# A change to a kernel

A Trainium2 kernel in raw Bass. Each change is traced through the code before it is run; then its result is given, and at the end why.

## The inputs

The reference program's inputs, by name, type and shape:

~~~text
L0_attn_x: float32 [1, 2048, 128]
L0_attn_Wq: float32 [128, 128]
L0_attn_bq: float32 [128]
L0_attn_Wk: float32 [128, 128]
L0_attn_bk: float32 [128]
L0_attn_Wv: float32 [128, 128]
L0_attn_bv: float32 [128]
L0_attn_q_conv: float32 [128, 4]
L0_attn_k_conv: float32 [128, 4]
L0_attn_v_conv: float32 [128, 4]
L0_attn_Wa: float32 [128, 16]
L0_attn_ba: float32 [16]
L0_attn_Wb: float32 [128, 16]
L0_attn_bb: float32 [16]
L0_attn_Wg: float32 [128, 128]
L0_attn_bg: float32 [128]
L0_attn_gn_scale: float32 [128]
L0_attn_gn_bias: float32 [128]
L0_attn_Wo: float32 [128, 128]
L0_attn_bo: float32 [128]
L0_ffn_Wr1: float32 [128, 64]
L0_ffn_br1: float32 [64]
L0_ffn_ln_scale: float32 [64]
L0_ffn_ln_bias: float32 [64]
L0_ffn_Wr2: float32 [64, 8]
L0_ffn_br2: float32 [8]
L0_ffn_W1: float32 [8, 128, 1024]
L0_ffn_b1: float32 [8, 1024]
L0_ffn_W2: float32 [8, 512, 128]
L0_ffn_b2: float32 [8, 128]
L1_attn_ln1_scale: float32 [128]
L1_attn_ln1_bias: float32 [128]
L1_attn_Wq: float32 [128, 16, 8]
L1_attn_bq: float32 [16, 8]
L1_attn_Wk: float32 [128, 16, 8]
L1_attn_bk: float32 [16, 8]
L1_attn_Wv: float32 [128, 16, 8]
L1_attn_bv: float32 [16, 8]
L1_attn_Wo: float32 [16, 8, 128]
L1_attn_bo: float32 [128]
L1_attn_ln2_scale: float32 [128]
L1_attn_ln2_bias: float32 [128]
L1_attn_W1: float32 [128, 512]
L1_attn_b1: float32 [512]
L1_attn_W2: float32 [512, 128]
L1_attn_b2: float32 [128]
L1_ffn_Win: float32 [128, 64]
L1_ffn_bin_: float32 [64]
L1_ffn_W1: float32 [64, 16]
L1_ffn_b1: float32 [64, 16]
L1_ffn_W2: float32 [64, 16]
L1_ffn_b2: float32 [64]
L1_ffn_Wout: float32 [64, 128]
L1_ffn_bout: float32 [128]
L2_attn_wq: float32 [128, 128]
L2_attn_wk: float32 [128, 128]
L2_attn_wv: float32 [128, 128]
L2_attn_wgq: float32 [128, 64]
L2_attn_wgk: float32 [128, 64]
L2_attn_wgv: float32 [128, 64]
L2_attn_r_out_w: float32 [64, 128]
L2_attn_gate_local_w: float32 [16, 8]
L2_attn_gate_remote_w: float32 [16, 8]
L2_attn_w_out: float32 [128, 128]
L2_ffn_W_r: float32 [128, 128]
L2_ffn_W_k: float32 [128, 128]
L2_ffn_W_v: float32 [128, 128]
L2_ffn_mu_r: float32 [128]
L2_ffn_mu_k: float32 [128]
L3_attn_Wq: float32 [128, 1024]
L3_attn_Wkv: float32 [128, 2048]
L3_attn_Wo: float32 [1024, 128]
L3_attn_bo: float32 [128]
L3_ffn_attn_nw: float32 [128]
L3_ffn_attn_nb: float32 [128]
L3_ffn_wg: float32 [128, 8]
L3_ffn_inter_w: float32 [8, 128, 512]
L3_ffn_inter_b: float32 [8, 512]
L3_ffn_output_w: float32 [8, 512, 128]
L3_ffn_output_b: float32 [8, 128]
L3_ffn_res_inter_w: float32 [128, 512]
L3_ffn_res_inter_b: float32 [512]
L3_ffn_res_output_w: float32 [512, 128]
L3_ffn_res_output_b: float32 [128]
L3_ffn_res_coef: float32 [128, 2]
~~~

## The kernel

This version passes the check below. Parts that the changes do not touch are left out, as marked.

~~~python
import math
from contextlib import ExitStack, contextmanager
import concourse.bass as bass
from concourse import mybir
F32 = mybir.dt.float32
ALU = mybir.AluOpType
ACT = mybir.ActivationFunctionType
AX = mybir.AxisListType
ds = bass.ds
P = 128
TOK = 2048
CH = 512
NCH = TOK // CH
NT = TOK // P
HEADS, HD = 16, 8
LN_EPS = 1e-5
class Named:
    pass
def sbuf(nc, name, shape):
    return nc.sbuf_tensor(f"{name}_{nc.next_id()}", shape, F32)
def psum(nc, name, shape):
    return nc.psum_tensor(f"{name}_{nc.next_id()}", shape, F32)
def cs(c):
    return slice(c * CH, (c + 1) * CH)
@contextmanager
def stage(nc, *signals):
    sems = [nc.alloc_semaphore(f"{name}_{nc.next_id()}") for name in signals]
    with nc.Block() as block:
        yield (block, *sems)
    nc.clear_and_free_semaphores(sems)
    nc.all_engine_barrier()
# ... lines 32 to 45 left out
    for name, rows in VECTORS.items():
# ... lines 47 to 51 left out
def constants(nc, m, inp, alloc, x_dram):
    at, tiles = row_of_vectors()
    m.at = at
    m.ident = alloc("ident", [P, P])
# ... lines 56 to 61 left out
    m.ones = alloc("ones", [P, P])
    m.cols = alloc("cols", [P, tiles * P])
    m.col = lambda name, i=0, n=P: m.cols[0:n, at[name] + i:at[name] + i + 1]
    with ExitStack() as own:
        rows = own.enter_context(sbuf(nc, "vector_rows", [P, tiles, P]))
        turned = own.enter_context(psum(nc, "vectors_turned", [P, tiles, CH]))
        with stage(nc, "rows_zeroed", "ones_set", "shaped", "rows_loaded", "vectors_turned", "cols_ready",
# ... lines 69 to 71 left out
            def _(pool):
# ... lines 73 to 84 left out
                pool.affine_select(out=blocks, in_=blocks, compare_op=ALU.is_ge, fill=0.0, base=0,
                                   pattern=[[-HD, HEADS], [0, HD]], channel_multiplier=1).then_inc(shaped, 1)
                pool.wait_ge(shaped, 3)
                pool.affine_select(out=blocks, in_=blocks, compare_op=ALU.is_ge, fill=0.0, base=HD - 1,
                                   pattern=[[HD, HEADS], [0, HD]], channel_multiplier=-1).then_inc(shaped, 1)
                pool.affine_select(out=m.hdiv[:], in_=m.hdiv[:], compare_op=ALU.is_ge, fill=0.0, base=0,
                                   pattern=[[-32, 4]], channel_multiplier=1).then_inc(shaped, 1)
                pool.wait_ge(shaped, 5)
                pool.affine_select(out=m.hdiv[:], in_=m.hdiv[:], compare_op=ALU.is_ge, fill=0.0, base=31,
                                   pattern=[[32, 4]], channel_multiplier=-1).then_inc(shaped, 1)
            def load(eng, names):
                for name in names:
                    tile, r = divmod(at[name], P)
                    src = inp[name]
                    if len(src.shape) == 2:
                        src = src.rearrange("a b -> (a b)")
# ... lines 101 to 104 left out
            def _(sp):
                sp.dma_start(m.xn[:].rearrange("p (n f) -> p n f", f=P), x_dram.rearrange("b (n p) f -> p (b n) f", p=P)).then_inc(x_loaded, 16)
                sp.wait_ge(rows_zeroed, 1)
                load(sp, list(VECTORS)[0::2])
                sp.wait_ge(x_loaded, 16)
            @block.scalar
            def _(act):
                act.wait_ge(rows_zeroed, 1)
                load(act, list(VECTORS)[1::2])
            @block.vector
            def _(dve):
                dve.memset(rows[:], 0.0).then_inc(rows_zeroed, 1)
                for t in range(tiles):
                    dve.wait_ge(vectors_turned, t + 1)
                    dve.tensor_copy(m.cols[:, t * P:(t + 1) * P], turned[:, t, 0:P]).then_inc(cols_ready, 1)
                dve.wait_ge(shaped, 6)
                dve.tensor_reduce(m.hmod[:], m.head_ones[:].rearrange("p (g i d) -> p i g d", g=4, i=4)[:, :, :, 0],
                                  AX.X, ALU.max).then_inc(cols_ready, 1)
                dve.tensor_reduce(m.eye8[:], m.ident[:].rearrange("p (h e) -> p e h", e=HD),
                                  AX.X, ALU.max).then_inc(cols_ready, 1)
            @block.tensor
            def _(pe):
                pe.wait_ge(shaped, 6)
                pe.wait_ge(rows_loaded, 16 * len(VECTORS))
                for t in range(tiles):
                    pe.transpose(turned[:, t, 0:P], rows[:, t, :], m.ident[:]).then_inc(vectors_turned, 1)
def turn_in(nc, m):
    with ExitStack() as own:
        ps = own.enter_context(psum(nc, "x_turned", [P, NCH, CH]))
        with stage(nc, "x_turned", "xT_ready") as (block, x_turned, xT_ready):
            @block.tensor
            def _(pe):
                for n in range(NT):
                    c, k = divmod(n, CH // P)
                    pe.transpose(ps[:, c, k * P:(k + 1) * P], m.xn[:, n * P:(n + 1) * P], m.ident[:]).then_inc(x_turned, 1)
            @block.vector
            def _(dve):
# ... lines 142 to 148 stand in the diff
        with stage(nc, "y_turned", "y_copied", "y_stored") as (block, y_turned, y_copied, y_stored):
            @block.tensor
            def _(pe):
                for n in range(NT):
                    c, k = divmod(n, CH // P)
# ... lines 154 to 168 stand in the diff
    w = slice(0, width)
    with ExitStack() as own:
        mean = own.enter_context(psum(nc, "ln_mean", [P, NCH, CH]))
        var = own.enter_context(psum(nc, "ln_var", [P, NCH, CH]))
        cen = own.enter_context(sbuf(nc, "ln_centered", [P, TOK]))
        work = own.enter_context(sbuf(nc, "ln_work", [P, TOK]))
        epst = own.enter_context(sbuf(nc, "ln_eps", [P, 1]))
        with stage(nc, "eps_set", "mean_ready", "centered", "squared", "var_ready", "logged", "inverted", "normed",
                   "scaled", "activated", "loaded") as (
                block, eps_set, mean_ready, centered, squared, var_ready, logged, inverted, normed, scaled, activated,
                loaded):
            @block.sync
            def _(sp):
                for tile, source in loads:
                    sp.dma_start(tile, source).then_inc(loaded, 16)
                if loads:
                    sp.wait_ge(loaded, 16 * len(loads))
            @block.tensor
            def _(pe):
                for c in range(NCH):
                    pe.matmul(mean[w, c, :], m.mean_w[w, w], src[w, cs(c)], start=True, stop=True).then_inc(mean_ready, 1)
                for c in range(NCH):
                    pe.wait_ge(squared, c + 1)
                    pe.matmul(var[w, c, :], m.mean_w[w, w], work[w, cs(c)], start=True, stop=True).then_inc(var_ready, 1)
# ... lines 193 to 226 left out
        def _(sp):
            for dst, src in loads[0::2]:
                sp.dma_start(dst, src).then_inc(loaded, 16)
            sp.wait_ge(loaded, 16 * len(loads))
        @block.scalar
        def _(act):
            for dst, src in loads[1::2]:
                act.dma_start(dst, src).then_inc(loaded, 16)
# ... lines 235 to 237 left out
    sb = lambda name, shape: own.enter_context(sbuf(nc, name, shape))
# ... lines 239 to 248 left out
def l0_project(nc, m, r, w):
    with ExitStack() as own:
        sb = lambda name, shape: own.enter_context(sbuf(nc, name, shape))
# ... lines 252 to 255 left out
        ps = own.enter_context(psum(nc, "proj", [P, 2, 4, CH]))
        tmp = sb("tmp", [P, TOK])
        sq = sb("sq", [P, 2, TOK])
        norm_eps = sb("norm_eps", [P, 1])
        QKV = ((r.q, "L0_attn_bq"), (r.k, "L0_attn_bk"), (r.bv, "L0_attn_bv"))
# ... lines 261 to 370 left out
def l0_join(nc, m, r):
    GJ = 8
    NG = NSEG // GJ
    with ExitStack() as own:
        sb = lambda name, shape: own.enter_context(sbuf(nc, name, shape))
# ... lines 376 to 378 left out
        add = own.enter_context(psum(nc, "o_carried", [P, NCH, CH]))
        Zj = r.Z[:].rearrange("p k (e j) -> p k j e", e=HD)
        WIDE = [P, GJ, HEADS, HD]
        hb = m.head_ones[:].rearrange("p (h e) -> p h e", e=HD).unsqueeze(1).to_broadcast(WIDE)
        blocks = lambda x: x.rearrange("p j (h e) -> p j h e", e=HD)
        wide = lambda x: x.unsqueeze(2).to_broadcast(WIDE)
# ... lines 385 to 448 left out
        sb = lambda name, shape: own.enter_context(sbuf(nc, name, shape))
# ... lines 450 to 453 left out
        ps = own.enter_context(psum(nc, "group_sums", [P, CH]))
# ... lines 455 to 458 left out
            def _(act):
                act.activation(sq[:], r.o[:], ACT.Square, accum_out=st[:, 1:2]).then_inc(summed, 1)
                act.wait_ge(chain, 5)
                act.activation(st[:, 4:5], st[:, 4:5], ACT.Sqrt).then_inc(std_ready, 1)
            @block.tensor
            def _(pe):
                pe.wait_ge(summed, 2)
                pe.matmul(ps[:, 0:2], m.head_ones[:], st[:, 0:2], start=True, stop=True).then_inc(over_heads, 1)
                for c in range(NCH):
                    pe.wait_ge(gated, c + 1)
                    pe.matmul(po[:, c, :], wo[:], r.o[:, cs(c)], start=True, stop=True).then_inc(projected, 1)
# ... lines 470 to 472 left out
                def link(ins):
                    n[0] += 1
                    ins.then_inc(chain, 1)
                    dve.wait_ge(chain, n[0])
# ... lines 477 to 494 left out
EXPERTS = 8
FF = 512
FT = FF // P
def expert_weights(nc, m, h, width, w, bias, k, renormalize, wT, kept=None, post=None):
    SH = [P, NT, EXPERTS]
    SQ = [P, NT, EXPERTS, EXPERTS]
    with ExitStack() as own:
        sb = lambda name, shape: own.enter_context(sbuf(nc, name, shape))
        p, sel = sb("probs", SH), sb("selected", [P, 2, NT, EXPERTS])
# ... lines 504 to 507 left out
        logits = own.enter_context(psum(nc, "router_logits", [P, NT, EXPERTS]))
        turned = own.enter_context(psum(nc, "weights_turned", [P, NCH, CH]))
# ... lines 510 to 514 left out
            def _(pool):
                pool.memset(lower[:], 1.0).then_inc(lower_set, 1)
                pool.wait_ge(lower_set, 1)
                pool.affine_select(out=lower[:], in_=lower[:], compare_op=ALU.is_gt, fill=0.0, base=0,
                                   pattern=[[1, EXPERTS], [-1, EXPERTS]], channel_multiplier=0).then_inc(lower_shaped, 1)
# ... lines 520 to 538 left out
            def _(act):
                act.wait_ge(less_max, 1)
                act.activation(p[:], p[:], ACT.Exp).then_inc(exp_ready, 1)
# ... lines 542 to 544 left out
                def link(ins):
                    n[0] += 1
                    ins.then_inc(chain, 1)
                    dve.wait_ge(chain, n[0])
# ... lines 549 to 579 left out
def expert_sum(nc, m, src, w1, w2, halves, b1, b2, wT, scan=None):
    HT = halves * FT
    with ExitStack() as own:
        sb = lambda name, shape: own.enter_context(sbuf(nc, name, shape))
# ... lines 584 to 587 left out
        hid = sb("hidden", [P, 2, FT, CH])
# ... lines 589 to 591 left out
        ups = own.enter_context(psum(nc, "up", [P, 4, CH]))
        yps = own.enter_context(psum(nc, "down", [P, 2, CH]))
# ... lines 594 to 792 left out
def layer0_router(nc, m, inp, wT, loads):
    with ExitStack() as own:
        sb = lambda name, shape: own.enter_context(sbuf(nc, name, shape))
# ... lines 796 to 800 left out
        with psum(nc, "router_up", [R, NCH, CH]) as ps, stage(nc, "up", "biased") as (block, up, biased):
            @block.tensor
            def _(pe):
                for c in range(NCH):
                    pe.matmul(ps[:, c, :], wr1[:], m.xn[:, cs(c)], start=True, stop=True).then_inc(up, 1)
            @block.scalar
            def _(act):
                for c in range(NCH):
                    act.wait_ge(up, c + 1)
                    act.activation(h[:, cs(c)], ps[:, c, :], ACT.Identity, bias=m.col("L0_ffn_br1", 0, R)).then_inc(biased, 1)
        layernorm(nc, m, h, h, 1e-6, width=R, scale=m.col("L0_ffn_ln_scale", 0, R), bias=m.col("L0_ffn_ln_bias", 0, R),
                  after=ACT.Gelu_apprx_tanh, loads=loads)
        expert_weights(nc, m, h, R, wr2[:], br2[:], 2, True, wT)
def layer0(nc, m, inp):
    with ExitStack() as own:
        sb = lambda name, shape: own.enter_context(sbuf(nc, name, shape))
        r = Named()
        r.bv, r.a, r.nab, r.gate = (sb("r_" + name, [P, TOK]) for name in ("bv", "a", "nab", "gate"))
        r.Z, r.wo = sb("r_Z", [P, 2, HD * NSEG]), sb("r_wo", [P, 2, TOK])
        with ExitStack() as inner:
            sb = lambda name, shape: inner.enter_context(sbuf(nc, name, shape))
            wT = sb("weights_T", [EXPERTS, TOK])
            w, loads = l0_weights(nc, inner, inp)
            layer0_router(nc, m, inp, wT[:], loads)
            r.q, r.k = sb("r_q", [P, TOK]), sb("r_k", [P, TOK])
            l0_project(nc, m, r, w)
            scan = Named()
# ... lines 828 to 831 left out
            scan.Zk, scan.Zq, scan.aZ, scan.outer = (sb(n, [P, 2, HD * NSEG]) for n in ("Z_k", "Z_q", "a_Z", "u_k"))
            scan.u = sb("u", [P, 2, NSEG])
            scan.kq = sb("kq_spread", [P, 2, 2, HD, 2, NSEG])
            scan.ps = inner.enter_context(psum(nc, "kq_raw", [P, CH]))
            expert_sum(nc, m, m.xn, inp["L0_ffn_W1"], inp["L0_ffn_W2"], 2, "L0_ffn_b1", "L0_ffn_b2", wT, scan)
# ... lines 837 to 900 stand in the diff
                    for f in range(FT):
# ... lines 902 to 908 stand in the diff
        ups, yps = own.enter_context(psum(nc, "mlp_up", [P, 4, CH])), own.enter_context(psum(nc, "mlp_down", [P, 2, CH]))
        with stage(nc, "up", "hidden", "down", "based", "added") as (block, up, hidden, down, based, added):
            @block.tensor
            def _(pe):
                for c in range(NCH):
                    for f in range(FT):
                        if c:
                            pe.wait_ge(hidden, (c - 1) * FT + f + 1)
                        pe.matmul(ups[:, f, :], wa[:, f * P:(f + 1) * P], src[:, cs(c)], start=True, stop=True).then_inc(up, 1)
                    if c >= 2:
                        pe.wait_ge(added, c - 1)
                    for f in range(FT):
                        pe.wait_ge(hidden, c * FT + f + 1)
                        mm = pe.matmul(yps[:, c % 2, :], wb[:, f, :], hid[:, c % 2, f, :], start=(f == 0), stop=(f == FT - 1))
                    mm.then_inc(down, 1)
            @block.scalar
            def _(act):
                for c in range(NCH):
                    if c >= 2:
                        act.wait_ge(down, c - 1)
                    for f in range(FT):
                        act.wait_ge(up, c * FT + f + 1)
                        act.activation(hid[:, c % 2, f, :], ups[:, f, :], ACT.Gelu_apprx_tanh, bias=m.col(b1, f))\
                           .then_inc(hidden, 1)
            @block.gpsimd
            def _(pool):
                for c in range(NCH):
                    pool.tensor_tensor(m.x[:, cs(c)], m.x[:, cs(c)], base[:, cs(c)], ALU.add).then_inc(based, 1)
            @block.vector
            def _(dve):
                for c in range(NCH):
                    dve.wait_ge(down, c + 1)
                    dve.wait_ge(based, c + 1)
                    dve.scalar_tensor_tensor(out=m.x[:, cs(c)], in0=yps[:, c % 2, :], scalar=m.col(b2),
                                             in1=m.x[:, cs(c)], op0=ALU.add, op1=ALU.add).then_inc(added, 1)
def layer1_attention(nc, m, inp):
    KEPS = 1e-3
    with ExitStack() as own:
        sb = lambda name, shape: own.enter_context(sbuf(nc, name, shape))
        y, q, xres = sb("l1_y", [P, TOK]), sb("phi_q", [P, TOK]), sb("x_res", [P, TOK])
        wq, wkv, wo, bkv = sb("w_q", [P, P]), sb("w_kv", [P, 2 * P]), sb("w_o", [P, P]), sb("b_kv", [1, 2 * P])
        loads = [(wq[:], inp["L1_attn_Wq"].rearrange("i h d -> i (h d)")),
# ... lines 951 to 990 left out
                def _(act):
                    for c in range(NCH):
                        act.wait_ge(q_logits, c + 1)
                        act.activation(q[:, cs(c)], qps[:, c, :], ACT.Relu, bias=m.col("L1_attn_bq")).then_inc(q_biased, 1)
# ... lines 995 to 1063 left out
def layer1_ffn(nc, m, inp):
    U, INNER = 64, 16
    UT = U * INNER // P
    PER = P // INNER
    with ExitStack() as own:
        sb = lambda name, shape: own.enter_context(sbuf(nc, name, shape))
# ... lines 1070 to 1072 left out
        s, hid, g = sb("units", [U, TOK]), sb("unit_hidden", [P, 2, CH]), sb("unit_out", [U, TOK])
# ... lines 1074 to 1124 left out
            def _(act):
                for k in range(NCH * UT):
                    c, i = divmod(k, UT)
                    act.wait_ge(spread, k + 1)
                    if k >= 2:
                        act.wait_ge(summed, k - 1)
                    act.activation(hid[:, k % 2, :], hps[:, k % 2, :], ACT.Relu, bias=m.col("L1_ffn_b1", i),
                                   scale=m.col("L1_ffn_W1", i)).then_inc(hidden, 1)
# ... lines 1133 to 1151 left out
        sb = lambda name, shape: own.enter_context(sbuf(nc, name, shape))
# ... lines 1153 to 1159 left out
        ps = own.enter_context(psum(nc, "rk", [P, 4, CH]))
# ... lines 1161 to 1193 left out
            def _(pool):
                pool.memset(prev[:, 0:1], 0.0).then_inc(zeroed, 1)
                pool.tensor_copy(prev[:, 1:TOK], m.xn[:, 0:TOK - 1]).then_inc(prev_ready, 1)
                for c in range(NCH):
                    pool.wait_ge(gated, c + 1)
                    pool.tensor_tensor(m.x[:, cs(c)], m.x[:, cs(c)], rr[:, cs(c)], ALU.add).then_inc(added, 1)
# ... lines 1200 to 1221 left out
def l2_window(nc, m, inp, r):
    STEPS = TOK // (2 * WIN)
    KW = 2 * WIN
    with ExitStack() as own:
        sb = lambda name, shape: own.enter_context(sbuf(nc, name, shape))
# ... lines 1227 to 1242 left out
        tps = own.enter_context(psum(nc, "window_turned", [P, 2, CH]))
# ... lines 1244 to 1427 left out
def l2_latent(nc, m, inp, r):
    NL = LAT
    W = LH * NL
    LD = 64
    with ExitStack() as own:
        sb = lambda name, shape: own.enter_context(sbuf(nc, name, shape))
        wg = sb("w_latent", [P, 3, LD])
# ... lines 1435 to 1444 left out
        cps = own.enter_context(psum(nc, "latent_const", [P, CH]))
        qps = own.enter_context(psum(nc, "latent_q_raw", [P, CH]))
        sps = own.enter_context(psum(nc, "latent_qk", [P, 2, CH]))
        tps = own.enter_context(psum(nc, "latent_turned", [P, 2, CH]))
# ... lines 1449 to 1601 left out
def layer2_attention(nc, m, inp):
    with ExitStack() as own:
        sb = lambda name, shape: own.enter_context(sbuf(nc, name, shape))
# ... lines 1605 to 1616 left out
                def _(pe):
                    for c in range(NCH):
                        pe.matmul(ps[:, 0, c, :], w[:, 0, :], m.xn[:, cs(c)], start=True, stop=True).then_inc(q_raw, 1)
                        pe.matmul(ps[:, 1, c, :], w[:, 1, :], m.xn[:, cs(c)], start=True, stop=True).then_inc(k_raw, 1)
                @block.scalar
                def _(act):
                    for c in range(NCH):
                        act.wait_ge(q_raw, c + 1)
                        act.activation(r.q[:, cs(c)], ps[:, 0, c, :], ACT.Copy).then_inc(q_ready, 1)
                @block.vector
                def _(dve):
                    for i, name in enumerate(("L2_attn_gate_local_w", "L2_attn_gate_remote_w")):
                        dve.tensor_scalar(gate_w[:, i, :], m.head_ones[:], m.col(name), None, ALU.mult).then_inc(gates, 1)
                    for c in range(NCH):
                        dve.wait_ge(k_raw, c + 1)
                        dve.tensor_copy(r.k[:, cs(c)], ps[:, 1, c, :]).then_inc(k_ready, 1)
# ... lines 1633 to 1638 left out
        with stage(nc, "logits", "gated", "rem_raw", "local_scaled", "rem_scaled", "mixed", "projected", "added") as (
# ... lines 1640 to 1658 left out
            def _(act):
                for c in range(NCH):
                    if c >= 2:
                        act.wait_ge(mixed, c - 1)
                    for i in range(2):
                        act.wait_ge(logits, 2 * c + i + 1)
                        act.activation(gate[:, i, c % 2, :], gps[:, i, c % 2, :], ACT.Sigmoid).then_inc(gated, 1)
# ... lines 1666 to 1683 left out
def weave(a, b, early=0.0):
    out, i = [], 0
    for j, y in enumerate(b):
        while i < len(a) and i * len(b) <= (j + early) * len(a):
            out.append(a[i])
# ... lines 1689 to 1695 stand in the diff
    VW = 2 * DH + 1
    PAIRS = NT // 2
    LAG = 2
    ORDER = [NT - 1 - p // 2 if p % 2 == 0 else p // 2 for p in range(NT)]
    BLOCKS = NT + 1
    hi = slice(DH, P)
    UNITS = [("k", 0), ("k", 1), ("k", 2), ("k", 3), ("q", 0), ("q", 3), ("q", 1), ("q", 2)]
# ... lines 1703 to 1705 left out
    RING = 3
    slots, slot_of = [None], {}
    for p in range(2, NT + 2):
        for half in (1, 0):
            slot_of[p, half] = len(slots)
            slots.append((p, half))
    assert len(slots) % RING == 0
    for p in range(2):
        for half in (1, 0):
            slot_of[p, half] = slot_of[NT + p, half] - len(slots)
# ... lines 1716 to 1748 left out
    with ExitStack() as own:
        sb = lambda name, shape, dt=F32: own.enter_context(nc.sbuf_tensor(f"{name}_{nc.next_id()}", shape, dt))
        o_all = sb("o_all", [P, H // 2, NT, 2, DH])
        with ExitStack() as inner:
# ... lines 1753 to 1767 left out
            with stage(nc, "wv_loaded", "w_loaded0", "w_loaded1", "const_set", "q_raw", "k_raw", "v_raw", "q_high", "q_low", "k_highs",
# ... lines 1769 to 1822 left out
                def _(pool):
                    def finish(at, par, pair, piece):
# ... lines 1825 to 1831 left out
                        pool.tensor_tensor(o_all[:, ds(pair, 1), n, par, :], part(0).unsqueeze(1),
                                           den[:, par, 1, n].unsqueeze(1).unsqueeze(3).to_broadcast([P, 1, NT // 2, DH]), ALU.mult)\
# ... lines 1834 to 1838 left out
                        pool.tensor_tensor(diag, diag, tri[:], ALU.mult).then_inc(masked, 1)
                    def low(at, p):
                        buf, b0, n = place(p)
                        wait(pool, p_high, at(NT, p + 1))
                        turned_before(pool, low_turned, at, p)
# ... lines 1844 to 1849 stand in the diff
                        pool.affine_select(out=tri[:], in_=tri[:], compare_op=ALU.is_ge, fill=0.0, base=0,
                                           pattern=[[-1, P]], channel_multiplier=1).then_inc(const_set, 1)
                        pool.wait_ge(const_set, 3)
                    def head(at, par, i, first, last):
                        for p in range(NT):
# ... lines 1855 to 1866 left out
                def _(pe):
                    def free(at, p, half, first):
                        slot, ahead = slot_of[p, half] - RING, 0
                        if slot < 0:
                            slot, ahead = slot + len(slots), -1
                        if slots[slot] is None:
                            slot -= RING
                            if slot < 0:
                                slot, ahead = slot + len(slots), ahead - 1
# ... lines 1876 to 1882 left out
                    def unit_free(at, u):
                        kind = UNITS[u - 1][0]
                        wait(pe, q_low if kind == "q" else k_lows, at(NCH, unit_count((u - 1) % PAIRS), 1 if u else 0))
                    def project(at, par, u, b):
                        kind, c = UNITS[u]
# ... lines 1888 to 2070 left out
        tps = own.enter_context(psum(nc, "o_turned", [P, 2, CH]))
# ... lines 2072 to 2074 left out
        with stage(nc, "turned", "copied", "projected", "added") as (block, turned, copied, projected, added):
            @block.tensor
            def _(pe):
# ... lines 2078 to 2081 left out
                for i in range(NCH * KT):
# ... lines 2083 to 2085 left out
                    for n in range(4):
                        mm = pe.transpose(tps[:, i % 2, n * P:(n + 1) * P], o_all[:, k, ORDER.index(4 * c + n), :, :].rearrange("p r d -> p (r d)"), m.ident[:])
                    mm.then_inc(turned, 1)
# ... lines 2089 to 2092 left out
            def _(act):
                for i in range(NCH * KT):
                    act.wait_ge(turned, i + 1)
                    if i >= 2:
                        act.wait_ge(projected, i - 1)
                    act.activation(oT[:, i % 2, :], tps[:, i % 2, :], ACT.Copy).then_inc(copied, 1)
            @block.vector
            def _(dve):
                for c in range(NCH):
                    dve.wait_ge(projected, (c + 1) * KT)
                    dve.scalar_tensor_tensor(out=m.x[:, cs(c)], in0=ops[:, c, :], scalar=m.col("L3_attn_bo"),
                                             in1=m.x[:, cs(c)], op0=ALU.add, op1=ALU.add).then_inc(added, 1)
def build(nc, inp, out):
    with ExitStack() as own:
        m = Named()
        alloc = lambda name, shape: own.enter_context(sbuf(nc, name, shape))
        m.x = alloc("x_features", [P, TOK])
# ... lines 2110 to 2121 stand in the diff
    import concourse.bacc as _bacc
    from concourse import mybir as _mybir
    from concourse.bass_utils import run_bass_kernel_spmd as _run
    nc = _bacc.Bacc("TRN2", target_bir_lowering=False, num_devices=1)
    arrays, args = {}, {}
    for name in inputs:
        a = _np.ascontiguousarray(inputs[name])
        arrays[f"in_{name}_dram"] = a
        args[name] = nc.dram_tensor(f"in_{name}_dram", a.shape, _mybir.dt.from_np(a.dtype), kind="ExternalInput").ap()
    shape, dtype = _OUTS[0]
    out = nc.dram_tensor("out_0_dram", shape, _mybir.dt.from_np(_np.dtype(dtype)), kind="ExternalOutput").ap()
# ... lines 2133 to 2135 left out
~~~

## The check

Each version is built for the chip and then run in the instruction-level simulator with its race detector on. The run must end, and the outputs must be finite and agree with the reference within bounds. A version can fail by a data race, a semaphore race, a deadlock, NaN or inf, wrong values, a read of memory that it has not written, or a refusal by the build. The simulator fills memory that was never written with NaN and refuses most reads of bytes that still belong to an earlier tile.

## Change 1, to the kernel above

~~~diff
--- before.py
+++ after.py
@@ -142,7 +142,7 @@
                 for c in range(NCH):
                     dve.wait_ge(x_turned, (c + 1) * (CH // P))
                     dve.tensor_copy(m.x[:, cs(c)], ps[:, c, :]).then_inc(xT_ready, 1)
-def turn_out(nc, m, out_dram):
+def turn_out(nc, m, out_dram, r):
     with ExitStack() as own:
         xtm = own.enter_context(sbuf(nc, "y_token_major", [P, NT, P]))
         ps = own.enter_context(psum(nc, "y_turned", [P, NCH, CH]))
@@ -154,15 +154,17 @@
                     pe.transpose(ps[:, c, k * P:(k + 1) * P], m.x[:, n * P:(n + 1) * P], m.ident[:]).then_inc(y_turned, 1)
             @block.vector
             def _(dve):
-                for c in range(NCH):
-                    dve.wait_ge(y_turned, (c + 1) * (CH // P))
-                    dve.tensor_copy(xtm[:, 4 * c:4 * c + 4, :], ps[:, c, :].rearrange("p (n f) -> p n f", f=P))\
-                       .then_inc(y_copied, 1)
+                dve.wait_ge(r.gathered, 16 * NT)
+                for n in range(NT):
+                    c, k = divmod(n, CH // P)
+                    dve.wait_ge(y_turned, n + 1)
+                    dve.scalar_tensor_tensor(out=xtm[:, n, :], in0=r.moe[:, n, :], scalar=r.weight[:, n:n + 1],
+                                             in1=ps[:, c, k * P:(k + 1) * P], op0=ALU.mult, op1=ALU.add).then_inc(y_copied, 1)
             @block.sync
             def _(sp):
                 out = out_dram.rearrange("b (n p) f -> p (b n) f", p=P)
                 for c in range(NCH):
-                    sp.wait_ge(y_copied, c + 1)
+                    sp.wait_ge(y_copied, 4 * c + 4)
                     sp.dma_start(out[:, 4 * c:4 * c + 4, :], xtm[:, 4 * c:4 * c + 4, :]).then_inc(y_stored, 16)
                 sp.wait_ge(y_stored, 16 * NCH)
 def layernorm(nc, m, src, dst, eps, width=P, scale=None, bias=None, after=None, loads=()):
@@ -837,64 +839,125 @@
         r.o = own.enter_context(sbuf(nc, "r_o", [P, TOK]))
         l0_join(nc, m, r)
         l0_output(nc, m, inp, r)
-def layer3_experts(nc, m, inp):
-    CAP = max(4, TOK // EXPERTS)
+CAP = max(4, TOK // EXPERTS)
+ST = CAP // P
+SLOTS = EXPERTS * CAP
+DROPPED = float(2 * SLOTS)
+def layer3_moe(nc, m, inp, r):
     with ExitStack() as own:
         sb = lambda name, shape: own.enter_context(sbuf(nc, name, shape))
-        wg, coef_w = sb("w_gate", [P, EXPERTS]), sb("w_coef", [P, 2])
+        w1, w2 = sb("w_up3", [P, EXPERTS, FF]), sb("w_down3", [P, EXPERTS, FT, P])
+        b2 = sb("b_down3", [P, EXPERTS, P])
+        disp = nc.dram_tensor(f"dispatched_{nc.next_id()}", [SLOTS, P], F32, kind="Internal").ap()
+        r.expert_rows = nc.dram_tensor(f"expert_rows_{nc.next_id()}", [SLOTS, P], F32, kind="Internal").ap()
+        loaded, zeroed, scattered = (nc.alloc_semaphore(f"{n}_{nc.next_id()}") for n in ("experts_loaded", "disp_zeroed", "scattered"))
+        moe_route(nc, m, inp, r, disp, w1, w2, b2, loaded, zeroed, scattered)
+        moe_experts(nc, m, r, disp, w1, w2, b2, loaded, scattered)
+        nc.clear_and_free_semaphores([loaded, zeroed, scattered])
+        nc.all_engine_barrier()
+def moe_route(nc, m, inp, r, disp, w1x, w2x, b2x, loaded, zeroed, scattered):
+    SH = [P, NT, EXPERTS]
+    with ExitStack() as own:
+        sb = lambda name, shape: own.enter_context(sbuf(nc, name, shape))
+        wgc = sb("w_gate_coef", [P, EXPERTS + 2])
         w1, w2 = sb("w_res_up", [P, FF]), sb("w_res_down", [P, FT, P])
-        y, wT = sb("attn_out", [P, TOK]), sb("weights_T3", [EXPERTS, TOK])
+        y = sb("attn_out", [P, TOK])
         dif = sb("coef_dif", [P, 2, P])
-        cf = sb("coef", [P, 2, TOK])
+        cf = sb("coef", [P, TOK])
         hid = sb("res_hidden", [P, 2, FT, CH])
+        late, rank, base = sb("later_tokens", [P, P]), sb("rank", [P, EXPERTS]), sb("slot_base", [P, EXPERTS])
+        e = sb("exps", [P, NT, EXPERTS + 2])
+        sel, tmp = sb("selected", SH), sb("tmp_e", SH)
+        pre = sb("counts", [P, 5, NT, EXPERTS])
+        t = sb("per_token", [P, 9, NT])
+        rows = sb("y_rows", [P, NT, P])
         layernorm(nc, m, m.xn, y, 1e-12, scale=m.col("L3_ffn_attn_nw"), bias=m.col("L3_ffn_attn_nb"),
-                  loads=[(wg[:], inp["L3_ffn_wg"]), (coef_w[:], inp["L3_ffn_res_coef"]), (w1[:], inp["L3_ffn_res_inter_w"]),
+                  loads=[(wgc[:, 0:EXPERTS], inp["L3_ffn_wg"]), (wgc[:, EXPERTS:], inp["L3_ffn_res_coef"]),
+                         (w1[:], inp["L3_ffn_res_inter_w"]),
                          (w2[:], inp["L3_ffn_res_output_w"].rearrange("(t p) n -> p t n", p=P))])
-        expert_weights(nc, m, y, P, wg[:], None, 1, False, wT[:], kept=CAP)
-        with psum(nc, "coef_logits", [P, 2, CH]) as cps, psum(nc, "res_up", [P, 4, CH]) as ups, \
+        with psum(nc, "router_pos", [P, CH]) as lp, psum(nc, "res_up", [P, 4, CH]) as ups, \
                 psum(nc, "res_down", [P, 2, CH]) as yps, \
-                stage(nc, "dif_ready", "logits", "coef_ready", "wT_done", "up", "hidden", "down", "res_weighted", "summed") as (
-                block, dif_ready, logits, coef_ready, wT_done, up, hidden, down, res_weighted, summed):
-            @block.vector
-            def _(dve):
-                dve.tensor_scalar(dif[:, 0, 0:1], coef_w[:, 0:1], coef_w[:, 1:2], None, ALU.subtract).then_inc(dif_ready, 1)
-                dve.wait_ge(dif_ready, 1)
-                dve.tensor_copy(dif[:, 1, :], dif[:, 0, 0:1].to_broadcast([P, P])).then_inc(dif_ready, 1)
-                for c in range(NCH):
-                    dve.wait_ge(coef_ready, 2 * c + 2)
-                    dve.tensor_tensor(wT[:, cs(c)], wT[:, cs(c)], cf[0:EXPERTS, 1, cs(c)], ALU.mult).then_inc(wT_done, 1)
-                    dve.tensor_tensor(m.x[:, cs(c)], m.x[:, cs(c)], m.xn[:, cs(c)], ALU.add).then_inc(summed, 1)
-                for c in range(NCH):
-                    dve.wait_ge(down, c + 1)
-                    dve.scalar_tensor_tensor(out=cf[:, 0, cs(c)], in0=yps[:, c % 2, :], scalar=m.col("L3_ffn_res_output_b"),
-                                             in1=cf[:, 0, cs(c)], op0=ALU.add, op1=ALU.mult).then_inc(res_weighted, 1)
-                    dve.wait_ge(res_weighted, c + 1)
-                    dve.wait_ge(summed, NCH)
-                    dve.tensor_tensor(m.x[:, cs(c)], m.x[:, cs(c)], cf[:, 0, cs(c)], ALU.add).then_inc(summed, 1)
+                stage(nc, "const_set", "late_ready", "logits_ready", "less_max", "exp_ready", "chain", "selected", "counted",
+                      "pos_ready", "slots_ready", "y_turned", "rows_ready", "dif_ready", "coef_logits", "coef_ready",
+                      "up", "hidden", "down", "res_weighted", "summed") as (
+                block, const_set, late_ready, logits_ready, less_max, exp_ready, chain, selected, counted,
+                pos_ready, slots_ready, y_turned, rows_ready, dif_ready, coef_logits, coef_ready,
+                up, hidden, down, res_weighted, summed):
+            logits = lp[:, 0:NT * (EXPERTS + 2)].rearrange("p (n e) -> p n e", e=EXPERTS + 2)
+            pos = lp[:, 2 * P:2 * P + NT * EXPERTS]
+            @block.sync
+            def _(sp):
+                sp.dma_start(w1x[:], inp["L3_ffn_inter_w"].rearrange("e p f -> p e f")).then_inc(loaded, 16)
+                sp.wait_ge(const_set, 1)
+                sp.dma_start(disp.rearrange("(n p) f -> p n f", p=P), r.moe[:]).then_inc(zeroed, 16)
+                sp.dma_start(w2x[:], inp["L3_ffn_output_w"].rearrange("e (t p) n -> p e t n", p=P)).then_inc(loaded, 16)
+                sp.dma_start(b2x[:], inp["L3_ffn_output_b"].partition_broadcast(P)).then_inc(loaded, 16)
+            @block.gpsimd
+            def _(pool):
+                pool.memset(r.moe[:], 0.0).then_inc(const_set, 1)
+                pool.iota(rank[:], pattern=[[-1, EXPERTS]], base=EXPERTS, channel_multiplier=0,
+                          allow_small_or_imprecise_dtypes=True).then_inc(const_set, 1)
+                pool.iota(base[:], pattern=[[CAP, EXPERTS]], base=-1, channel_multiplier=0,
+                          allow_small_or_imprecise_dtypes=True).then_inc(const_set, 1)
+                pool.memset(late[:], -1.0).then_inc(const_set, 1)
+                pool.wait_ge(const_set, 4)
+                pool.affine_select(out=late[:], in_=late[:], compare_op=ALU.is_gt, fill=0.0, base=0,
+                                   pattern=[[-1, P]], channel_multiplier=1).then_inc(late_ready, 1)
+                pool.wait_ge(zeroed, 16)
+                pool.wait_ge(rows_ready, NCH)
+                pool.wait_ge(slots_ready, 1)
+                for n in range(NT):
+                    pool.indirect_dma_start(out=disp, out_offset=bass.IndirectOffsetOnAxis(ap=r.slot[:, n:n + 1], axis=0),
+                                            in_=rows[:, n, :], in_offset=None, bounds_check=SLOTS - 1, oob_is_err=False)\
+                        .then_inc(scattered, 16)
+                pool.wait_ge(scattered, 16 * NT)
             @block.tensor
             def _(pe):
+                for n in range(NT):
+                    mm = pe.matmul(logits[:, n, :], y[:, n * P:(n + 1) * P], wgc[:], start=True, stop=True)
+                mm.then_inc(logits_ready, 1)
                 pe.wait_ge(dif_ready, 2)
                 for c in range(NCH):
                     if c >= 2:
-                        pe.wait_ge(coef_ready, 2 * (c - 1))
-                    pe.matmul(cps[:, c % 2, :], dif[:, 1, :], y[:, cs(c)], start=True, stop=True).then_inc(logits, 1)
+                        pe.wait_ge(coef_ready, c - 1)
+                    pe.matmul(yps[:, c % 2, :], dif[:, 1, :], y[:, cs(c)], start=True, stop=True).then_inc(coef_logits, 1)
+                    for k in range(4):
+                        n = 4 * c + k
+                        mm = pe.transpose(ups[:, c, k * P:(k + 1) * P], y[:, n * P:(n + 1) * P], m.ident[:])
+                    mm.then_inc(y_turned, 1)
+                def positions():
+                    pe.wait_ge(selected, 1)
+                    pe.wait_ge(late_ready, 1)
+                    pe.matmul(pos, late[:], sel[:].rearrange("p n e -> p (n e)"), start=True, stop=False)
+                    pe.wait_ge(counted, 1)
+                    pe.matmul(pos, m.ones[:], pre[:, 4].rearrange("p n e -> p (n e)"), start=False, stop=True).then_inc(pos_ready, 1)
                 for c in range(NCH):
                     for f in range(FT):
                         if c:
                             pe.wait_ge(hidden, (c - 1) * FT + f + 1)
+                        else:
+                            pe.wait_ge(rows_ready, f + 1)
                         pe.matmul(ups[:, f, :], w1[:, f * P:(f + 1) * P], y[:, cs(c)], start=True, stop=True).then_inc(up, 1)
+                    if c == 0:
+                        positions()
                     if c >= 2:
                         pe.wait_ge(res_weighted, c - 1)
+                    else:
+                        pe.wait_ge(coef_ready, NCH)
                     for f in range(FT):
                         pe.wait_ge(hidden, c * FT + f + 1)
                         mm = pe.matmul(yps[:, c % 2, :], w2[:, f, :], hid[:, c % 2, f, :], start=(f == 0), stop=(f == FT - 1))
                     mm.then_inc(down, 1)
             @block.scalar
             def _(act):
-                for c in range(NCH):
-                    act.wait_ge(logits, c + 1)
-                    act.activation(cf[:, 0, cs(c)], cps[:, c % 2, :], ACT.Sigmoid).then_inc(coef_ready, 1)
-                    act.activation(cf[:, 1, cs(c)], cps[:, c % 2, :], ACT.Sigmoid, scale=-1.0).then_inc(coef_ready, 1)
+                act.wait_ge(less_max, 2)
+                act.activation(e[:], e[:], ACT.Exp).then_inc(exp_ready, 1)
+                for c in range(NCH):
+                    act.wait_ge(y_turned, c + 1)
+                    act.activation(rows[:, 4 * c:4 * c + 4, :].rearrange("p n f -> p (n f)"), ups[:, c, :], ACT.Copy)\
+                        .then_inc(rows_ready, 1)
+                    act.wait_ge(coef_logits, c + 1)
+                    act.activation(cf[:, cs(c)], yps[:, c % 2, :], ACT.Sigmoid).then_inc(coef_ready, 1)
                 for c in range(NCH):
                     if c >= 2:
                         act.wait_ge(down, c - 1)
@@ -902,7 +965,142 @@
                         act.wait_ge(up, c * FT + f + 1)
                         act.activation(hid[:, c % 2, f, :], ups[:, f, :], ACT.Gelu_apprx_tanh,
                                        bias=m.col("L3_ffn_res_inter_b", f)).then_inc(hidden, 1)
-        expert_sum(nc, m, y, inp["L3_ffn_inter_w"], inp["L3_ffn_output_w"], 1, "L3_ffn_inter_b", "L3_ffn_output_b", wT)
+            @block.vector
+            def _(dve):
+                n = [0]
+                def link(ins):
+                    n[0] += 1
+                    ins.then_inc(chain, 1)
+                    dve.wait_ge(chain, n[0])
+                wide = lambda x: x.unsqueeze(2).to_broadcast(SH)
+                dve.tensor_scalar(dif[:, 0, 0:1], wgc[:, EXPERTS:EXPERTS + 1], wgc[:, EXPERTS + 1:], None, ALU.subtract)\
+                   .then_inc(dif_ready, 1)
+                dve.wait_ge(dif_ready, 1)
+                dve.tensor_copy(dif[:, 1, :], dif[:, 0, 0:1].to_broadcast([P, P])).then_inc(dif_ready, 1)
+                dve.wait_ge(logits_ready, 1)
+                link(dve.tensor_reduce(t[:, 0, :], logits[:, :, 0:EXPERTS], AX.X, ALU.max))
+                dve.tensor_tensor(e[:, :, 0:EXPERTS], logits[:, :, 0:EXPERTS], wide(t[:, 0, :]), ALU.subtract).then_inc(less_max, 1)
+                link(dve.tensor_reduce(t[:, 1, :], logits[:, :, EXPERTS:], AX.X, ALU.max))
+                dve.tensor_tensor(e[:, :, EXPERTS:], logits[:, :, EXPERTS:], t[:, 1, :].unsqueeze(2).to_broadcast([P, NT, 2]),
+                                  ALU.subtract).then_inc(less_max, 1)
+                dve.wait_ge(exp_ready, 1)
+                dve.wait_ge(const_set, 4)
+                link(dve.scalar_tensor_tensor(out=tmp[:], in0=e[:, :, 0:EXPERTS], scalar=1.0,
+                                              in1=rank[:].unsqueeze(1).to_broadcast(SH), op0=ALU.is_ge, op1=ALU.mult))
+                link(dve.tensor_reduce(t[:, 2, :], tmp[:], AX.X, ALU.max))
+                link(dve.tensor_tensor(sel[:], rank[:].unsqueeze(1).to_broadcast(SH), wide(t[:, 2, :]), ALU.is_equal))
+                dve.tensor_copy(pre[:, 0], sel[:]).then_inc(selected, 1)
+                dve.wait_ge(selected, 1)
+                for k in range(4):
+                    d = 1 << k
+                    dve.tensor_copy(pre[:, k + 1, 0:d], pre[:, k, 0:d]).then_inc(chain, 1)
+                    n[0] += 1
+                    link(dve.tensor_tensor(pre[:, k + 1, d:], pre[:, k, d:], pre[:, k, 0:NT - d], ALU.add))
+                dve.tensor_copy(t[:, 0, 0:1], pre[:, 4, 0, 0:1]).then_inc(counted, 1)
+                link(dve.tensor_tensor(tmp[:], sel[:], base[:].unsqueeze(1).to_broadcast(SH), ALU.mult))
+                link(dve.tensor_reduce(t[:, 3, :], tmp[:], AX.X, ALU.add))
+                link(dve.tensor_reduce(t[:, 4, :], e[:, :, 0:EXPERTS], AX.X, ALU.add))
+                link(dve.tensor_reduce(t[:, 5, :], e[:, :, EXPERTS:], AX.X, ALU.add))
+                link(dve.tensor_tensor(t[:, 4, :], t[:, 4, :], t[:, 5, :], ALU.mult))
+                link(dve.reciprocal(t[:, 5, :], t[:, 4, :]))
+                link(dve.tensor_tensor(t[:, 5, :], t[:, 5, :], e[:, :, EXPERTS + 1], ALU.mult))
+                dve.wait_ge(pos_ready, 1)
+                link(dve.tensor_tensor(tmp[:], pos.rearrange("p (n e) -> p n e", e=EXPERTS), sel[:], ALU.mult))
+                link(dve.tensor_reduce(t[:, 6, :], tmp[:], AX.X, ALU.add))
+                link(dve.tensor_scalar(t[:, 7, :], t[:, 6, :], float(CAP), DROPPED, ALU.is_gt, ALU.mult))
+                link(dve.tensor_tensor(t[:, 3, :], t[:, 3, :], t[:, 6, :], ALU.add))
+                dve.tensor_tensor(r.slot[:], t[:, 3, :], t[:, 7, :], ALU.add).then_inc(slots_ready, 1)
+                link(dve.tensor_scalar(t[:, 8, :], t[:, 6, :], float(CAP), None, ALU.is_le))
+                dve.tensor_tensor(r.weight[:], t[:, 8, :], t[:, 5, :], ALU.mult).then_inc(slots_ready, 1)
+                for c in range(NCH):
+                    dve.tensor_tensor(m.x[:, cs(c)], m.x[:, cs(c)], m.xn[:, cs(c)], ALU.add).then_inc(summed, 1)
+                for c in range(NCH):
+                    dve.wait_ge(coef_ready, c + 1)
+                    dve.wait_ge(down, c + 1)
+                    dve.scalar_tensor_tensor(out=cf[:, cs(c)], in0=yps[:, c % 2, :], scalar=m.col("L3_ffn_res_output_b"),
+                                             in1=cf[:, cs(c)], op0=ALU.add, op1=ALU.mult).then_inc(res_weighted, 1)
+                    dve.wait_ge(res_weighted, c + 1)
+                    dve.wait_ge(summed, NCH)
+                    dve.tensor_tensor(m.x[:, cs(c)], m.x[:, cs(c)], cf[:, cs(c)], ALU.add).then_inc(summed, 1)
+def moe_experts(nc, m, r, disp, w1, w2, b2, loaded, scattered):
+    with ExitStack() as own:
+        sb = lambda name, shape: own.enter_context(sbuf(nc, name, shape))
+        slots = sb("slot_rows", [P, NT, P])
+        xs = sb("slot_features", [P, SLOTS])
+        hid = sb("expert_hidden", [P, 2, FT, CAP])
+        out = sb("expert_out", [P, EXPERTS, ST, P])
+        tps = own.enter_context(psum(nc, "slots_turned", [P, 2, CH]))
+        ups = own.enter_context(psum(nc, "expert_up", [P, 2, FT, CAP]))
+        dps = own.enter_context(psum(nc, "expert_down", [P, 2, CH]))
+        with stage(nc, "rows0", "rows1", "rows2", "rows3", "turned", "features", "up", "hidden", "down", "biased") as (
+                block, rows0, rows1, rows2, rows3, turned, features, up, hidden, down, biased):
+            rows = (rows0, rows1, rows2, rows3)
+            @block.sync
+            def _(sp):
+                sp.wait_ge(scattered, 16 * NT)
+                src = disp.rearrange("(n p) f -> p n f", p=P)
+                for c in range(NCH):
+                    sp.dma_start(slots[:, 4 * c:4 * c + 4, :], src[:, 4 * c:4 * c + 4, :]).then_inc(rows[c], 16)
+                dst = r.expert_rows.rearrange("(e s p) f -> p e s f", s=ST, p=P)
+                for e in range(EXPERTS):
+                    sp.wait_ge(biased, e + 1)
+                    sp.dma_start(dst[:, e, :, :], out[:, e, :, :]).then_inc(r.stored, 16)
+                sp.wait_ge(r.stored, 16 * EXPERTS)
+            @block.tensor
+            def _(pe):
+                def turn(c):
+                    pe.wait_ge(rows[c], 16)
+                    if c >= 2:
+                        pe.wait_ge(features, c - 1)
+                    for k in range(4):
+                        mm = pe.transpose(tps[:, c % 2, k * P:(k + 1) * P], slots[:, 4 * c + k, :], m.ident[:])
+                    mm.then_inc(turned, 1)
+                def down_of(e):
+                    if e >= 2:
+                        pe.wait_ge(biased, e - 1)
+                    for s in range(ST):
+                        for f in range(FT):
+                            pe.wait_ge(hidden, e * FT + f + 1)
+                            mm = pe.matmul(dps[:, e % 2, s * P:(s + 1) * P], hid[:, e % 2, f, s * P:(s + 1) * P], w2[:, e, f, :],
+                                           start=(f == 0), stop=(f == FT - 1))
+                    mm.then_inc(down, 1)
+                turn(0)
+                pe.wait_ge(loaded, 48)
+                for e in range(EXPERTS):
+                    if e % 2 == 0 and e // 2 + 1 < NCH:
+                        turn(e // 2 + 1)
+                    pe.wait_ge(features, e // 2 + 1)
+                    for f in range(FT):
+                        if e >= 2:
+                            pe.wait_ge(hidden, (e - 2) * FT + f + 1)
+                        pe.matmul(ups[:, e % 2, f, :], w1[:, e, f * P:(f + 1) * P], xs[:, e * CAP:(e + 1) * CAP],
+                                  start=True, stop=True).then_inc(up, 1)
+                    if e:
+                        down_of(e - 1)
+                down_of(EXPERTS - 1)
+            @block.scalar
+            def _(act):
+                for e in range(EXPERTS):
+                    if e >= 2:
+                        act.wait_ge(down, e - 1)
+                    for f in range(FT):
+                        act.wait_ge(up, e * FT + f + 1)
+                        act.activation(hid[:, e % 2, f, :], ups[:, e % 2, f, :], ACT.Gelu_apprx_tanh,
+                                       bias=m.col("L3_ffn_inter_b", e * FT + f)).then_inc(hidden, 1)
+            @block.vector
+            def _(dve):
+                dve.wait_ge(loaded, 48)
+                for c in range(NCH):
+                    dve.wait_ge(turned, c + 1)
+                    dve.tensor_copy(xs[:, cs(c)], tps[:, c % 2, :]).then_inc(features, 1)
+                    for e in (2 * c - 1, 2 * c):
+                        if e >= 0:
+                            bias_out(dve, e, down, biased, dps, b2, out)
+                bias_out(dve, EXPERTS - 1, down, biased, dps, b2, out)
+def bias_out(dve, e, down, biased, dps, b2, out):
+    dve.wait_ge(down, e + 1)
+    dve.tensor_tensor(out[:, e, :, :], dps[:, e % 2, 0:CAP].rearrange("p (s f) -> p s f", f=P),
+                      b2[:, e, :].unsqueeze(1).to_broadcast([P, ST, P]), ALU.add).then_inc(biased, 1)
 def hidden_mlp(nc, m, src, wa, wb, b1, b2, base):
     with ExitStack() as own:
         hid = own.enter_context(sbuf(nc, "mlp_hidden", [P, 2, FT, CH]))
@@ -1689,7 +1887,7 @@
             i += 1
         out.append(y)
     return out + a[i:]
-def layer3_attention(nc, m, inp):
+def layer3_attention(nc, m, inp, r):
     H, DH = 16, 64
     SCALE, EPS = DH ** -0.5, 1e-8
     LIFT = 2.0 ** 14
@@ -1844,6 +2042,11 @@
                         pool.tensor_tensor(flat(pl[:, buf, b0:b0 + n, :]), flat(p32[:, buf, b0:b0 + n, :]),
                                            flat(ph[:, buf, b0:b0 + n, :]), ALU.subtract).then_inc(p_low, 1)
                     def prologue(at):
+                        pool.wait_ge(r.stored, 16 * EXPERTS)
+                        for n in range(NT):
+                            pool.indirect_dma_start(out=r.moe[:, n, :], out_offset=None, in_=r.expert_rows,
+                                                    in_offset=bass.IndirectOffsetOnAxis(ap=r.slot[:, n:n + 1], axis=0),
+                                                    bounds_check=SLOTS - 1, oob_is_err=False).then_inc(r.gathered, 16)
                         pool.memset(tri[:], 1.0).then_inc(const_set, 1)
                         pool.memset(v2[:, :, :, 2 * DH:VW + 1], 1.0).then_inc(const_set, 1)
                         pool.wait_ge(const_set, 2)
@@ -2110,12 +2313,19 @@
         m.xn = alloc("xn_features", [P, TOK])
         constants(nc, m, inp, alloc, inp["L0_attn_x"])
         turn_in(nc, m)
-        for branches in ((layer0,), (layer1_attention, layer1_ffn), (layer2_attention, layer2_ffn),
-                         (layer3_attention, layer3_experts)):
+        for branches in ((layer0,), (layer1_attention, layer1_ffn), (layer2_attention, layer2_ffn)):
             layernorm(nc, m, m.x, m.xn, LN_EPS)
             for branch in branches:
                 branch(nc, m, inp)
-        turn_out(nc, m, out)
+        r = Named()
+        r.moe, r.weight = alloc("moe_rows", [P, NT, P]), alloc("moe_weight", [P, NT])
+        r.slot = own.enter_context(nc.sbuf_tensor(f"slot_{nc.next_id()}", [P, NT], mybir.dt.uint32))
+        r.stored, r.gathered = (nc.alloc_semaphore(f"{n}_{nc.next_id()}") for n in ("experts_stored", "moe_gathered"))
+        layernorm(nc, m, m.x, m.xn, LN_EPS)
+        layer3_moe(nc, m, inp, r)
+        layer3_attention(nc, m, inp, r)
+        turn_out(nc, m, out, r)
+        nc.clear_and_free_semaphores([r.stored, r.gathered])
 _OUTS = [((1, 2048, 128), 'float32')]
 def kernel(**inputs):
     import numpy as _np
~~~

### Trace

1. Hunks in order.
- `turn_out`: takes `r`; DVE waits `r.gathered`, then per tile n combines `r.moe[:, n, :]`, `r.weight` and a 128-column piece of PSUM `ps`; SP waits `4 * c + 4`.
- `layer3_moe`: DRAM `disp` and `expert_rows`, weights, semaphores `loaded`, `zeroed`, `scattered`.
- `moe_route`: routing, slot numbers, zero fill, 16 scatters, residual MLP; PSUM `lp` 1 bank, `ups` 4, `yps` 2.
- `moe_experts`: 2 + 4 + 2 banks; `ups` is `[P, 2, FT, CAP]`.
- Attention prologue: wait on `r.stored`, 16 gathers into `r.moe`.
- `build`: `r` tensors, experts before attention, `turn_out` last.

2. Can `turn_out` lose data order? The PE increments `y_turned` once per transpose; DVE waits `n + 1`, so tile n's bytes are complete. SP waits 4, 8, 12, 16 and stores four tiles each time. The bytes are ordered.

3. Is the bank ordered as well? `ps` is `[P, NCH, CH]` fp32, so c picks one 2 KiB bank and k a quarter of it. At n=0 DVE passes `dve.wait_ge(y_turned, n + 1)` with the value 1 and reads `ps[:, 0, 0:128]`. The PE has no wait in its loop, and after transpose 0 it goes to `ps[:, 0, 128:256]`: same bank, all four quadrants. At n=5 the read is bank 1, columns 128–255, while transposes 6 and 7 write columns 256–511 of bank 1. At n=15 nothing remains. The removed code waited `(c + 1) * (CH // P)`, so a bank was finished before DVE touched it; the new wait drops that. The `r.gathered` wait comes first on DVE and may let the PE get ahead, but no transpose raises it, so it orders nothing here. The Trainium skill's PSUM page states that a TensorE write and a VectorE read of one bank and quadrant collide even at disjoint columns, raising an error and returning wrong data. This stays open as a fault.

4. Does `moe_experts` have the same shape? CAP = max(4, 2048 // 8) = 256, so `ups[:, e % 2, f, :]` is 1024 bytes; f=0 and f=1 share a bank, f=2 and f=3 the next. Each matmul has `.then_inc(up, 1)`, and ACT waits `e * FT + f + 1`. For e=0, f=0: `up` becomes 1 and ACT's Gelu reads columns 0–255 of the bank; the PE, whose `hidden` wait exists only under `if e >= 2`, issues f=1 into columns 256–511 of that bank. Nothing separates them. For e=2, f=1, the PE waits `hidden >= 2`, which concerns expert 0; ACT may be on expert 2's f=0 in the same bank. The last trip e=7 repeats it. This is met earlier in the program than step 3. The untouched MLP uses `[P, 4, CH]`, one bank per f, so it lacks this overlap.

5. Other PSUM sharing. `dps` gets one increment after both s groups, so DVE reads a finished bank, and the reuse waits on `biased`. `tps` increments after four transposes. In `moe_route`, `logits` takes columns 0–159 and `pos` columns 256–383 of `lp`; the PE writes `pos` only after `selected`, which follows DVE's reads of `logits`, and DVE reads `pos` after `pos_ready`. The start flag on `pos` clears bits, not data. `yps` is held by `coef_ready` and `res_weighted`, `ups` by `rows_ready` then `hidden`. Those are ordered.

6. Slot arithmetic. `late` keeps -1 where p > j, so the first matmul gives minus the later selections in the tile; `pre[:, 4]` is an inclusive scan over 16 tiles (d = 1, 2, 4, 8), summed by `m.ones`. `pos` is the 1-based rank. Slot = 256e - 1 + pos: the first is 0, the last 2047. With pos > 256, 4096 is added, past `bounds_check=SLOTS - 1`. The weight is 0 there and `r.moe` stays at its memset 0. The weight is the top probability 1 / sum times the second coefficient, as the removed `cf[:, 1]` factor gave. Values agree.

7. Does any new memory lack a writer? `disp` is zero-filled whole, and `pool.wait_ge(zeroed, 16)` precedes the scatters. `expert_rows` is stored for all 8 experts, and the prologue waits 128 on `r.stored`. `r.moe` is memset before the zero DMA reads it; the gathers come after. The 16 scatters share a semaphore, but only the full 256 is waited on, and their rows are distinct by step 6.

8. Deadlock in `moe_experts`? PE: turn(0), turn(1), up 0, up 1, down 0, then turn(2) needs `features >= 1`. DVE: features 1, bias 0 after down 1, features 2, bias 1 after down 2. At e=4 `features >= 3` needs bias 2, released by down 3 at e=3. At e=6 features 4 needs bias 4, released at e=5. No cycle. In `moe_route`, `positions()` waits on DVE work that needs `logits_ready`, `exp_ready` and `const_set`, all free of the PE's later work. It runs through.

9. Semaphores: `loaded` is waited on at 48 by PE and DVE; SP, PE, DVE and pool waits precede the clears after the stage's barrier. `slots_ready` 1 comes from the slot write, ahead of the weight write on the same queue. `r.gathered` is consumed in `turn_out` before the clear. These close.

10. Space: `moe_route` holds roughly 50 KiB besides 36 KiB of expert weights and the long-lived tensors, well below the limit. Attention now runs beside 8 KiB more of `r.moe`; its own sizes are left out, so no sum is possible. PSUM totals are 7 and 8 banks. Operands are legal: `scalar_tensor_tensor` in `turn_out` has one PSUM input, and the scatters are issued from GpSimd.

11. Weighing: routing, addresses, counts and waits hold up. Two places let engines share a PSUM bank unordered: `ups` halves in `moe_experts` (PE write against ACT read), met first, and `ps` quarters in `turn_out` (PE write against DVE read). The bytes themselves are disjoint, which leaves a chance that the check does not object. The forecast is a PSUM bank conflict, first at expert 0, f=1.

Verdict before the run: it fails with a data race (chance of passing: 35 in 100).

### Result

The version failed with a data race.

~~~text
PsumBankConflict: PSUM bank conflict (core 0): Activation READ(expert_up_8706) and the earlier PE WRITE(expert_up_8706) both use PSUM bank 2, partitions 0-31, and nothing orders them: the earlier instruction is PE instruction #1855 and engine Activation is only synchronized with PE instructions through #1854.
Prior Instruction I-8758 :  PE Matmult out=[dt.float32@expert_up_8706_set+256:[[2048, 128], [1, 256]]] in=[dt.float32@slot_features_8702_set:[[2048, 128], [1, 256]], dt.float32@w_up3_8179_set+128:[[4096, 128], [1, 128]]] start_tensor_calc=True stop_tensor_calc=True tile_size=(128, 128) tile_position=(0, 0)  update:S[up_8714]++1
Current Instruction I-8969 : ACT Activation wait:S[up_8714]>=1 out=[dt.float32@expert_hidden_8703_set:[[2048, 128], [1, 256]]] in=[dt.float32@expert_up_8706_set:[[2048, 128], [1, 256]], dt.float32@cols_59_set+128:[[256, 128], [1, 1]], 1, 0] func=ActivationFunctionType.Gelu_apprx_tanh  update:S[hidden_8715]++1
Prior Instruction Traceback:
  File 
~~~

## Trying a fix

Step 4 found it. The earlier instruction, PE #1855 (I-8758), is the f=1 write of `expert_up_8706` at +256; I-8969 is ACT's f=0 read, covered only through #1854. ACT must wait for both halves. Step 3's `turn_out` has the same slip. The traceback is cut.

~~~diff
--- before.py
+++ after.py
@@ -158,5 +158,5 @@
                 for n in range(NT):
                     c, k = divmod(n, CH // P)
-                    dve.wait_ge(y_turned, n + 1)
+                    dve.wait_ge(y_turned, (c + 1) * (CH // P))
                     dve.scalar_tensor_tensor(out=xtm[:, n, :], in0=r.moe[:, n, :], scalar=r.weight[:, n:n + 1],
                                              in1=ps[:, c, k * P:(k + 1) * P], op0=ALU.mult, op1=ALU.add).then_inc(y_copied, 1)
@@ -1085,5 +1085,5 @@
                         act.wait_ge(down, e - 1)
                     for f in range(FT):
-                        act.wait_ge(up, e * FT + f + 1)
+                        act.wait_ge(up, e * FT + (f // 2 + 1) * 2)
                         act.activation(hid[:, e % 2, f, :], ups[:, e % 2, f, :], ACT.Gelu_apprx_tanh,
                                        bias=m.col("L3_ffn_inter_b", e * FT + f)).then_inc(hidden, 1)
~~~

ACT now waits for 2, 2, 4, 4 within each expert, and DVE for 4, 8, 12, 16 in `turn_out`, so each bank is written out before its first read. Reuse two experts later is already safe, because `down_of(e - 2)` waited for all four `hidden` counts. The PE issues each pair without needing ACT's new work, so no cycle arises. The open risk is the indirect gathers and the left-out attention code, which the first fault may have hidden. Chance of passing: 83 in 100.

The patched version passed the check.

The run confirms that with both waits in place no bank conflict, hidden deadlock or wrong value remains in the check; the patched version was not run on a chip. The patch cures the fault. It gives up ACT's read of one half while the PE writes the other, and in `turn_out` the per-transpose start of DVE. The `turn_out` hunk was not tested alone, so the run does not prove it was needed.

## Why change 1 failed

The rule is that two engines must be ordered per PSUM bank and quadrant, not per byte. The Trainium skill's PSUM page says a chip is harmed too: a TensorE write with a ScalarE read in one bank and quadrant at the same time raises a collision error, and colliding reads mostly return wrong data. Before the change, `turn_out` waited for whole banks; the untouched MLP gives each f its own.

The trace in hindsight. The forecast was right, and step 4 decided it. The result settles step 11's doubt: disjoint bytes do not excuse the bank. Step 3's second fault, in `turn_out`, was not run on its own; the patched version lacks it, since DVE there waits `(c + 1) * (CH // P)`. Step 10 leaves the attention space sum open because its sizes are not printed; the message does not concern it, and the patched version passed the check with that layout unchanged.

To carry over. When a PSUM tile's per-step slice shrinks below 2 KiB, or a wait is made per slice, check that every matmul or transpose into the same bank and quadrants is ordered before or after the read, by a wait on one side or the other, not just the one whose bytes are read.
